# A change to a kernel

A Trainium2 kernel in raw Bass. Each change is traced through the code before it is run; then its result is given, and at the end why.

## The inputs

The reference program's inputs, by name, type and shape:

~~~text
x: float32 [12500, 64]
src: int32 [400000]
dst: int32 [400000]
edge_attr_64: float32 [400000, 64]
edge_type_8: int32 [400000]
node_type_4: int32 [12500]
L0_gnn_W1: float32 [128, 64]
L0_gnn_b1: float32 [64]
L0_gnn_W2: float32 [64, 64]
L0_gnn_b2: float32 [64]
L1_gnn_u: float32 [128, 64]
L1_gnn_W1: float32 [192, 64]
L1_gnn_b1: float32 [64]
L1_gnn_W2: float32 [64, 64]
L1_gnn_b2: float32 [64]
L2_gnn_W_gc: float32 [64, 3]
L2_gnn_b_gc: float32 [1, 3]
L2_gnn_W_lin: float32 [64, 64]
L2_gnn_b_lin: float32 [64]
L3_gnn_Wk: float32 [4, 64, 64]
L3_gnn_Wq: float32 [4, 64, 64]
L3_gnn_Wv: float32 [4, 64, 64]
L3_gnn_Wa: float32 [4, 64, 64]
L3_gnn_rel_att: float32 [4, 8, 16, 16]
L3_gnn_rel_msg: float32 [4, 8, 16, 16]
L3_gnn_rel_pri: float32 [4, 8]
~~~

## The kernel

This version passes the check below. Parts that the changes do not touch are left out, as marked.

~~~python
from contextlib import ExitStack
import concourse.bass as bass
from concourse import mybir
P = 128
SUB = 5
KS = 5
COLS = SUB * KS
F = 64
NB = 7
H, HD, ET, NTY = 4, 16, 8, 4
HR = HD + 1
ROW3 = H * (HR + 1)
AGW = F + 1
KEY = F + 2
# ... lines 15 to 22 left out
I32 = mybir.dt.int32
# ... lines 24 to 31 left out
def rows(table, index):
    return bass.IndirectOffsetOnAxis(ap=index, axis=0)
class Link:
    def __init__(self, eng, sem, base):
        self.eng, self.sem, self.base, self.n = eng, sem, base, 0
    def __call__(self, ins):
        ins.then_inc(self.sem, 1)
        self.n += 1
        self.eng.wait_ge(self.sem, self.base + self.n)
def gnn_program(nc, x, src, dst, attr, etype, ntype, w, out):
    N, E = x.shape[0], src.shape[0]
    J = E // P
    CL = J // SUB
    T = J // COLS
    NG = T * KS
# ... lines 47 to 51 left out
    assert E == P * SUB * CL and T * KS == CL and T % 2 == 1 and NT % NB == 0 and NBAT % 2 == 0 and NBAT >= 4
    NPAIR = T * PER
# ... lines 54 to 57 left out
    perm_d = scratch("perm", (E, KEY))
# ... lines 59 to 70 left out
    with ExitStack() as ctx, ExitStack() as ctx_a, ExitStack() as ctx_e, ExitStack() as ctx_b, ExitStack() as ctx_p, ExitStack() as ctx_0, ExitStack() as ctx_1, ExitStack() as ctx_2:
        def sb(name, shape, dt=F32, stack=ctx):
            return stack.enter_context(nc.sbuf_tensor(name, shape, dt))
        def sem(name):
            return ctx.enter_context(nc.semaphore(name))
# ... lines 76 to 79 left out
        src_i = sb("src_i", [P, SUB, CL + KS], I32)
        t_idx = sb("t_idx", [P, SUB, CL + KS], I32)
        cont = sb("cont", [P, SUB, CL + KS])
        first_i = sb("first_i", [P, SUB], I32)
# ... lines 84 to 88 left out
        iota_i = sb("iota_i", [P, P], I32)
        iota_bf = sb("iota_bf", [P, P], BF16)
        up_bf = sb("up_bf", [P, P], BF16)
        lo_bf = sb("lo_bf", [P, P], BF16)
        marks = sb("marks", [P, 20])
        eps_c = sb("eps_c", [P, 1])
        far_c = sb("far_c", [P, 1])
        deg = sb("deg", [P, NT])
        dmask = sb("dmask", [P, NT])
        rdeg = sb("rdeg", [P, NT])
        start_x = sb("start_x", [P, NT], I32)
        end_x = sb("end_x", [P, NT], I32)
        before_i = sb("before_i", [P, SUB], I32)
        head_x = sb("head_x", [P, SUB], I32)
        joined_x = sb("joined_x", [P, SUB], I32)
        head_n = sb("head_n", [P, SUB])
        apart = sb("apart", [P, SUB])
        dr = sb("dr", [P, NT])
        fj = sb("fj", [P, NC])
        fjp = sb("fjp", [P, NC])
        nt_i = sb("nt_i", [P, NT], I32)
        nmask = sb("nmask", [P, NTY, NT + 1])
        w_ab = sb("w_ab", [F, 2, F])
        b1_0 = sb("b1_0", [P, F])
        b2_0 = sb("b2_0", [P, F])
        w2_0 = sb("w2_0", [P, 2, F])
        w1_1 = sb("w1_1", [P, F])
        w1u_1 = sb("w1u_1", [F, F])
        u_col = sb("u_col", [F, 1])
        b1_1 = sb("b1_1", [F, 1])
        c_1 = sb("c_1", [F, 1])
        w2_1 = sb("w2_1", [F + 1, F])
        w_2 = sb("w_2", [F, F + 3])
        bgc = sb("bgc", [P, 3])
        blin = sb("blin", [P, F])
        w_kvq = sb("w_kvq", [P, NTY // 2, 3 * F])
        w_a3 = sb("w_a3", [F, NTY, F])
        w_rel = sb("w_rel", [P, ET, F])
        pri = sb("pri", [F, H, ET])
        cnt = sb("cnt", [P, NT])
        lo_of = sb("lo_of", [P, NPAIR])
        pair_i = sb("pair_i", [1, 2, NPAIR], I32)
        A = ctx_a
        s_hb = sb("s_hb", [P, SUB, CL + KS], BF16, A)
        d_hi = sb("d_hi", [P, SUB, CL + KS], U8, A)
        d_lo = sb("d_lo", [P, SUB, CL + KS], U8, A)
        zeros = sb("zeros", [P, COLS * F], F32, A)
        at = [sb(f"at{i}", [P, SUB, KS, KEY], F32, A) for i in range(2)]
        st_sh = [sb(f"st_sh{i}", [P, SUB, KS], BF16, A) for i in range(2)]
# ... lines 138 to 143 stand in the diff
        ends = sb("ends", [P, 4, NT], F32, A)
        ends_i = sb("ends_i", [P, NT], I32, A)
        jj = sb("jj", [P, NPAIR], I32, A)
        endT = sb("endT", [NT, 1], F32, A)
        words = side[:].rearrange("p t f -> p (t f)")
        dst_i = words[:, NT * F // 2:NT * F // 2 + SUB * CL].bitcast(I32).rearrange("p (s i) -> p s i", s=SUB)
        same = words[:, NT * F // 4:NT * F // 4 + SUB * CL // 4 + 1].bitcast(U8)[:, 0:SUB * CL].rearrange(
            "p (s i) -> p s i", s=SUB)
        C = ctx_p
        part_i = sb("part_i", [P, SUB, CL], I32, C)
        of_hi = [sb(f"of_hi{i}", [P, CHUNK, HIS], BF16, C) for i in range(2)]
        of_lo = [sb(f"of_lo{i}", [P, CHUNK, LOS], BF16, C) for i in range(2)]
        own_c = sb("own_c", [GRP * HIS, GRP], F32, C)
        own_h = sb("own_h", [GRP * HIS, HIS], F32, C)
        joint = sb("joint", [GRP * HIS, SUB, GRP, LOS], F32, C)
        by_lo = sb("by_lo", [GRP * HIS, SUB, LOS], F32, C)
        by_h = sb("by_h", [GRP * HIS, SUB, HIS * LOS], F32, C)
        C.close()
        joins_i = sb("joins_i", [1, 2, NC], I32, A)
        joins = sb("joins", [1, 2, NC], F32, A)
        rat = sb("rat", [F, ET, F], F32, A)
        xst = sb("xst", [P, NB, F], F32, A)
        bst = [sb(f"bst{i}", [P, NB, F], F32, A) for i in range(2)]
        xTs = [sb(f"xTs{i}", [F, NB, P], F32, A) for i in range(2)]
        oh_s = [sb(f"oh_s{i}", [P, SUB, NT], BF16, A) for i in range(2)]
        oh_lo = [sb(f"oh_lo{i}", [P, SUB, P], BF16, A) for i in range(2)]
        oh_hi = [sb(f"oh_hi{i}", [P, SUB, NT], BF16, A) for i in range(2)]
        prod = [sb(f"prod{i}", [P, SUB, NT], F32, A) for i in range(2)]
        past = sb("past", [NT, NPAIR], F32, A)
        nwork = sb("nwork", [P, 8, NT], F32, A)
        nwork_i = sb("nwork_i", [P, NT], I32, A)
        A.close()
        gi = [sb(f"gi{i}", [P, SUB, KS], I32) for i in range(2)]
        ct = [sb(f"ct{i}", [P, SUB, KS]) for i in range(2)]
        pn = [sb(f"pn{i}", [P, SUB, KS]) for i in range(2)]
        cur = sb("cur", [P, SUB, F])
        zst = sb("zst", [P, SUB, ROW3])
        ar = sb("ar", [P, SUB, H])
        mp = sb("mp", [P, SUB, H])
        dm = [sb(f"dm{i}", [P, 2, SUB, H]) for i in range(2)]
        al = [sb(f"al{i}", [P, SUB, H]) for i in range(2)]
        first_rows = sb("first_rows", [P, SUB, F])
        tails = sb("tails", [P, SUB, 2, H * HR])
        heads = sb("heads", [P, SUB, ROW3])
        hw = sb("hw", [P, 3, SUB, H])
        hc = sb("hc", [P, SUB, H * HR])
        sm = sb("sm", [P, 8, NB])
        s4 = sb("s4", [P, 6, NB, H])
        EDG = ctx_e
        gat = sb("gat", [P, KS, SUB, 2 * F], F32, EDG)
        edge0 = [sb(f"edge0{i}", [P, SUB, KS, F], F32, EDG) for i in range(2)]
        run_sb = [sb(f"run_sb{i}", [P, SUB, KS * ROW3], F32, EDG) for i in range(2)]
        p1 = sb("p1", [P, SUB, F], F32, EDG)
        ub = [sb(f"ub{i}", [P, SUB, F], F32, EDG) for i in range(2)]
        hT = [sb(f"hT{i}", [P, 3, P], F32, EDG) for i in range(2)]
        blk = [sb(f"blk{i}", [P, SUB, KEY], F32, EDG) for i in range(PER)]
        ohb = [sb(f"ohb{i}", [P, SUB, P], F32, ctx_b) for i in range(2)]
        ctx_b.close()
        pr = sb("pr", [P, SUB, F], F32, EDG)
        wm = [sb(f"wm{i}", [P, SUB, H, HR], F32, EDG) for i in range(2)]
        ta = sb("ta", [P, SUB, H, HR], F32, EDG)
        EDG.close()
        r1 = sb("r1", [P, NT, ROW3])
        ya = [sb(f"ya{i}", [P, NB, F]) for i in range(3)]
        yb = [sb(f"yb{i}", [P, NB, F]) for i in range(3)]
        sq = sb("sq", [P, NB, F])
        cT = sb("cT", [P, NB, P])
        N0 = ctx_0
        tailT = sb("tailT", [P, 2, NC], F32, N0)
        fullT = sb("fullT", [P, 2, NC], F32, N0)
        carT = sb("carT", [P, 2, NC + 1], F32, N0)
        N0.close()
        N1 = ctx_1
        comb = [sb(f"comb{i}", [P, NB, 2 * F], F32, N1) for i in range(3)]
        hTn = sb("hTn", [F + 1, NB, P], F32, N1)
        N1.close()
        N2 = ctx_2
        xm = [sb(f"xm{i}", [P, NB, NTY, F], F32, N2) for i in range(2)]
        xmT = [sb(f"xmT{i}", [P, NTY // 2, P], F32, N2) for i in range(2)]
        kvT = [sb(f"kvT{i}", [P, P], F32, N2) for i in range(2)]
        trow = [sb(f"trow{i}", [P, ET, 2 * F], F32, N2) for i in range(2)]
        N2.close()
        sel = sb("sel", [P, NB, NTY, F])
        src_in = sem("sources_in")
        ids_in, w_in, x_in, oob_in = sem("ids_in"), sem("w_in"), sem("x_in"), sem("joins_in")
        pre, prep_m, wprep2, prep_x = sem("pre"), sem("prep_m"), sem("wprep2"), sem("parts_done")
# ... lines 230 to 235 stand in the diff
        a_st, a_col, a_cnt, a_sum, a_base, a_init, a_oh, a_od, a_pos, a_prod, a_adv, a_red, a_idx, a_hist, a_pre, a_done = [
            sem("a_" + n) for n in ("staged", "key_column", "counted", "totals", "base", "start", "onehot", "onehot_dst",
                                    "ranks", "prod", "advance", "hist_step", "index", "hist", "prefix", "indices")]
        a_tab, a_end, a_ctm = sem("a_pair_tables"), sem("a_ends"), sem("a_count_sums")
        a_ld = [sem(f"a_ld{i}") for i in range(2)]
        a_sc = [sem(f"a_scat{i}") for i in range(2)]
        p_ld = [sem(f"p_block{i}") for i in range(PER)]
        p_oh, p_mm, p_ac, p_zero = [sem("p_" + n) for n in ("onehot", "sums", "added", "zeroed")]
        fr, fr_w, scat = sem("first_rows_in"), sem("first_rows_out"), sem("starts_scattered")
        b_p1, b_a, b_s, b_u, b_tr, b_h, b_msg, b_st = [
            sem("b_" + n) for n in ("open", "side", "run", "sum", "tr", "relu", "msg", "staged")]
        c_t1, c_s, c_st = sem("c_keep"), sem("c_run"), sem("c_staged")
        d_q, d_pr, d_ar, d_mp, d_m, d_dm, d_ex, d_wm, d_ta, d_acc, d_st = [
            sem("d_" + n) for n in ("side", "prod", "score", "open", "max", "diff", "exp", "wmsg",
                                    "decay", "acc", "staged")]
        g_in = [sem(f"gat_in{i}") for i in range(KS)]
        e_in = [sem(f"side_in{i}") for i in range(2)]
        r_out = [sem(f"run_out{i}") for i in range(2)]
        k_tl, k_tr, k_ev, k_fu, k_tb, k_row, k_in, k_fix, k_sc = [
            sem("k_" + n) for n in ("tails", "tr", "ev", "full", "trback", "rows", "heads_in", "heads_out", "scan")]
        prv = sem("before_in")
        n_r = [sem(f"n_rows{b}") for b in range(NBAT)]
        n_use, n_v, n_s, n_rt, n_m, n_ev = [{c: sem(f"n{c}_{n}") for c in "123"} for n in
                                            ("used", "dve", "squares", "root", "pe", "act")]
        n_out = {c: sem(f"n{c}_out") for c in "12"}
        tp1, tp2, tp4, tq = sem("t_xT"), sem("t_proj"), sem("t_prod"), sem("t_queries")
        ta1, ta2, ta3, tv = sem("t_xT_sb"), sem("t_kvT_sb"), sem("t_rows"), sem("t_masked")
        t_o = [sem(f"t_out{i}") for i in range(2)]
        ch_pre, ch_k = sem("ch_pre"), sem("ch_k")
        ch_n = {c: sem(f"ch_n{c}") for c in "123"}
        o_out = sem("out_written")
        def run_view(tp, width):
            return run_sb[tp][:, :, 0:KS * width].rearrange("p s (k f) -> p s k f", f=width)
        ZR = 10
        SPREAD = [[0], [1], [2, 3], [4], [5]]
        def tiles_of(tp):
            return (T + 1 - tp) // 2
        def sides(n, t, tp):
            return 16 * n * tiles_of(tp) + t * 8 + (16 if tp == 0 else 8)
        def gathered(eng, n, t, k):
            eng.wait_ge(g_in[k], (n * T + t) * (16 * SUB) + 16 * SUB)
        def scattered(eng, t, tp):
            eng.wait_ge(a_sc[tp], t * (8 * COLS) - (0 if tp == 0 else 8 * COLS))
        def all_scattered(eng):
            for tp in range(2):
                eng.wait_ge(a_sc[tp], 16 * COLS * ((T + 1 - tp) // 2))
# ... lines 282 to 295 left out
        def with_products(eng, body, products):
# ... lines 297 to 299 left out
            for first, last, more in ((2, NBAT - 1, True), (NBAT, T - 2, False)):
# ... lines 301 to 305 left out
            body(T - 1, 0, False)
        def each_iteration(eng, body):
            body(0, 0, True)
            with loop(eng, 1, T - 1, 2) as t:
# ... lines 310 to 337 left out
        def _(sp):
# ... lines 339 to 348 left out
            with nc.allow_non_contiguous_dma("small index rows"):
# ... lines 350 to 354 left out
            def load_attr(t, tp, first):
                if not first:
                    scattered(sp, t, tp)
                for s in range(SUB):
                    sp.dma_start(at[tp][:, s, :, 0:F], chains(attr)[:, s, bass.ds(t * (KS * F), KS * F)].rearrange(
# ... lines 360 to 363 left out
            with nc.allow_non_contiguous_dma("weights and small index rows"):
# ... lines 365 to 377 left out
            with loop(sp, NBAT + 2, T - 1, 2) as t:
                load_attr(t, 0, False)
                load_attr(t + 1, 1, False)
            load_attr(T - 1, 0, False)
            def first_out(n):
                sp.wait_ge(fr, 16 * SUB * (n + 1))
                sp.dma_start(chains(starts_d)[:, :, 0:F], first_rows[:]).then_inc(fr_w, 16)
                sp.wait_ge(fr_w, 16 * (n + 1))
            sp.wait_ge(scat, 16 * NT)
            first_out(0)
            blocks_d = perm_d.rearrange("(b p s) f -> p b s f", p=P, s=SUB)
            def load_block(j, i):
                at_block = sp.value_load(pair_i[0:1, 0, bass.ds(j, 1)], min_val=0, max_val=CL - 1)
                sp.dma_start(blk[i][:].unsqueeze(1), blocks_d[:, bass.ds(at_block, 1)]).then_inc(p_ld[i], 16)
            def edge_io(c, side_done, run_done, run_d, width, with_side):
                def load(t, tp):
                    sp.dma_start(edge0[tp][:].rearrange("p s k f -> p s (k f)"),
                                 chains(starts_d)[:, :, bass.ds(t * (KS * F), KS * F)]).then_inc(e_in[tp], 16)
                def store(t, tp):
                    sp.dma_start(chains(run_d)[:, :, bass.ds(t * (KS * width), KS * width)],
                                 run_view(tp, width).rearrange("p s k f -> p s (k f)")).then_inc(r_out[tp], 16)
                def body(t, tp):
                    if c == "b":
                        for i in range(PER):
                            sp.wait_ge(p_mm, t * PER + (i - PER + 1))
                            load_block(t * PER + i, i)
                    if with_side:
                        sp.wait_ge(side_done, t * KS)
                        load(t + 1, 1 - tp)
                    sp.wait_ge(run_done, t * KS)
                    store(t - 1, 1 - tp)
                if with_side:
                    load(0, 0)
                    load(1, 1)
                if c == "b":
                    for i in range(PER):
                        load_block(i, i)
                with loop(sp, 1, T - 3, 2) as t:
                    body(t, 1)
                    body(t + 1, 0)
                body(T - 2, 1)
                if c == "b":
                    for i in range(PER):
                        sp.wait_ge(p_mm, (T - 1) * PER + (i - PER + 1))
                        load_block((T - 1) * PER + i, i)
                sp.wait_ge(run_done, (T - 1) * KS)
                store(T - 2, 1)
                sp.wait_ge(run_done, T * KS)
                store(T - 1, 0)
# ... lines 427 to 433 stand in the diff
            all_scattered(sp)
            edge_io("b", b_a, b_s, run0, F, True)
            def table_out(c, b, table):
                sp.wait_ge(n_use[c], b + 1)
                sp.dma_start(node_tiles(table)[:, bass.ds(b * NB, NB), :], x_sb[:, bass.ds(b * NB, NB), :]
                             ).then_inc(n_out[c], 16)
            with loop(sp, 0, NBAT) as b:
                table_out("1", b, tab_x2)
            edge_io("c", None, c_s, run2, F, False)
            t_rows = tab_t.rearrange("(t p e) f -> p t (e f)", p=P, e=ET)
            with loop(sp, 0, NBAT - 1, 2) as b0:
                for j in range(2 * NB):
                    n = b0 * NB + j
                    sp.wait_ge(ta3, n * 2 + 4)
                    sp.dma_start(t_rows[:, bass.ds(n, 1), :], trow[j % 2][:].rearrange("p e f -> p (e f)").unsqueeze(1)
                                 ).then_inc(t_o[j % 2], 16)
                    if j % NB == NB - 1:
                        b = b0 + j // NB
                        sp.wait_ge(tq, b + 1)
                        sp.dma_start(node_tiles(tab_q)[:, bass.ds(b * NB, NB), :], side[:, bass.ds(b * NB, NB), :]
                                     ).then_inc(n_out["2"], 16)
            sp.wait_ge(scat, 2 * 16 * NT)
            first_out(1)
            edge_io("d", d_q, d_acc, run3, ROW3, True)
            for b in range(NBAT):
                sp.wait_ge(n_use["3"], b + 1)
                n = NB - (b == NBAT - 1)
                sp.dma_start(node_tiles(out[0:N - LAST, :])[:, b * NB:b * NB + n, :], x_sb[:, b * NB:b * NB + n, :]
                             ).then_inc(o_out, 16)
            sp.dma_start(out[N - LAST:N, :], x_sb[0:LAST, NT - 1, :]).then_inc(o_out, 16)
            sp.wait_ge(o_out, 16 * (NBAT + 1))
        @block.gpsimd
        def _(pool):
            pool.memset(ident[:], 0.0).then_inc(cst_p, 1)
            pool.memset(upper[:], 1.0).then_inc(cst_p, 1)
            pool.iota(head_x[:], [[CL, SUB]], base=-1, channel_multiplier=SUB * CL).then_inc(cst_p, 1)
            pool.iota(iota_i[:], [[1, P]], base=0, channel_multiplier=0).then_inc(cst_p, 1)
            pool.iota(jj[:], [[1, NPAIR]], base=0, channel_multiplier=0).then_inc(cst_p, 1)
            pool.wait_ge(cst_p, 5)
            pool.affine_select(out=ident[:], in_=ident[:], compare_op=ALU.not_equal, fill=1.0, base=0,
                               pattern=[[-1, P]], channel_multiplier=1).then_inc(cst_p, 1)
            pool.affine_select(out=upper[:], in_=upper[:], compare_op=ALU.is_ge, fill=0.0, base=-1,
                               pattern=[[1, P]], channel_multiplier=-1).then_inc(cst_p, 1)
            pool.memset(own_c[:], 1.0).then_inc(cst_c, 1)
            pool.memset(own_h[:], 0.0).then_inc(cst_c, 1)
            pool.wait_ge(cst_c, 2)
            pool.affine_select(out=own_c[:], in_=own_c[:], compare_op=ALU.is_ge, fill=0.0, base=0,
                               pattern=[[-HIS, GRP]], channel_multiplier=1).then_inc(cst_c, 1)
            pool.wait_ge(cst_c, 3)
            pool.affine_select(out=own_c[:], in_=own_c[:], compare_op=ALU.is_ge, fill=0.0, base=HIS - 1,
                               pattern=[[HIS, GRP]], channel_multiplier=-1).then_inc(cst_c, 1)
            for c in range(GRP):
                pool.wait_ge(cst_c, 4 + c)
                pool.affine_select(out=own_h[:], in_=own_h[:], compare_op=ALU.not_equal, fill=1.0, base=-HIS * c,
                                   pattern=[[-1, HIS]], channel_multiplier=1).then_inc(cst_c, 1)
# ... lines 489 to 501 stand in the diff
                pool.wait_ge(table_ready, ready)
                for i in range(SUB):
                    pool.indirect_dma_start(first_rows[:, i, :], None, table, rows(table, first_i[:, i:i + 1])
                                            ).then_inc(fr, 16)
            def to_starts(t):
                pool.indirect_dma_start(starts_d, rows(starts_d, start_x[:, t:t + 1]), side[:, t, :], None,
                                        bounds_check=E - 1, oob_is_err=False).then_inc(scat, 16)
            pool.wait_ge(l_ao, 16)
            pool.wait_ge(a_done, 1)
            pool.wait_ge(e0_z, 16 * T)
            first_of_chains(tab_a, l_ao, 16)
            for t in range(NT):
                to_starts(t)
            for i in range(2):
                pool.wait_ge(l_out[i], 16 + 8 * NBAT)
            def tensor_steps(t, k):
                opened = [i for step in SPREAD[:(k + 2) % KS + 1] for i in step]
                pool.wait_ge(b_msg, t * KS + (k - 3))
                pool.wait_ge(p_mm, t * PER + len(opened) - (PER if k < 3 else 0))
            def gathers(c, table, width, staged, per, used):
                def body(t, tp, first):
                    pool.wait_ge(staged, (t + 1) * per)
                    pool.nop(nofuse=True)
                    for k in range(KS):
                        if c == "b" and not first:
                            tensor_steps(t, k)
                        if c == "d" and not first:
                            pool.wait_ge(d_acc, t * KS + (k - 2))
                        if not first:
                            pool.wait_ge(used, t * KS + (k - 1 if c == "c" else k - KS + 1))
                            pool.nop(nofuse=True)
                        for s in range(SUB):
                            pool.indirect_dma_start(gat[:, k, s, 0:width], None, table,
                                                    rows(table, gi[tp][:, s, k:k + 1])).then_inc(g_in[k], 16)
                each_iteration(pool, body)
            def node_rows(run_d, width, n):
                for tp in range(2):
                    pool.wait_ge(r_out[tp], 16 + 16 * (n + 1) * tiles_of(tp))
                for s in range(SUB):
                    pool.indirect_dma_start(heads[:, s, 0:width], None, run_d, rows(run_d, head_x[:, s:s + 1])
                                            ).then_inc(k_in, 16)
                pool.wait_ge(k_row, n + 1)
                for s in range(SUB):
                    pool.indirect_dma_start(run_d, rows(run_d, joined_x[:, s:s + 1]), heads[:, s, 0:width], None,
                                            bounds_check=E - 1, oob_is_err=False).then_inc(k_fix, 16)
                pool.wait_ge(k_fix, 16 * SUB * (n + 1))
                for t in range(NT):
                    pool.indirect_dma_start(r1[:, t, 0:width], None, run_d, rows(run_d, end_x[:, t:t + 1])
                                            ).then_inc(n_r[t // NB], 16)
            gathers("b", tab_b, F, b_st, 2, b_u)
            node_rows(run0, F, 0)
            pool.wait_ge(n_out["1"], 16 * NBAT)
            gathers("c", tab_x2, F, c_st, 2, c_s)
            node_rows(run2, F, 1)
            pool.wait_ge(fr_w, 16)
            for tp in range(2):
                pool.wait_ge(e_in[tp], 16 * tiles_of(tp))
            for b in range(NBAT):
                pool.wait_ge(tq, b + 1)
                for t in range(b * NB, (b + 1) * NB):
                    to_starts(t)
            first_of_chains(tab_q, n_out["2"], 16 * NBAT)
            for i in range(2):
                pool.wait_ge(t_o[i], 16 + 8 * NT)
            gathers("d", tab_t, 2 * F, d_st, 2, d_wm)
            node_rows(run3, ROW3, 2)
        @block.scalar
        def _(act):
            act.wait_ge(zeroed, ZR)
            def stage_x(b):
                act.activation(xst[:], x_sb[:, bass.ds(b * NB, NB), :], ACT.Copy).then_inc(l_st, 1)
            def products(b, i):
                act.wait_ge(l_tr, b + 1)
                stage_x(b + 1)
                act.activation(xTs[i][:, 0:4, :], pair[0][0:F, 0:512].rearrange("p (c n) -> p c n", c=4),
                               ACT.Copy).then_inc(l_ev, 1)
                act.activation(xTs[i][:, 4:NB, :], pair[0][0:F, 512:512 + (NB - 4) * P]
                               .rearrange("p (c n) -> p c n", n=P), ACT.Copy).then_inc(l_ev, 1)
                act.wait_ge(l_mm, b + 1)
                act.wait_ge(l_out[i], b * 8 + (16 if i == 0 else 8))
                act.activation(bst[i][:], pair[1][:, 0:NB * P].rearrange("p (c n) -> p c n", n=P)[:, :, F:2 * F],
                               ACT.Copy).then_inc(l_b, 1)
            def stage_a(t, tp):
                cs = bass.ds(t * KS, KS)
                act.activation(st_sh[tp][:], s_hb[:, :, cs], ACT.Copy).then_inc(a_st, 1)
                act.activation(st_dh[tp][:], d_hi[:, :, cs], ACT.Copy).then_inc(a_st, 1)
                act.activation(st_dl[tp][:], d_lo[:, :, cs], ACT.Copy).then_inc(a_st, 1)
            def key_column(t, tp):
                act.activation(at[tp][:, :, :, AGW], src_i[:, :, bass.ds(t * KS, KS)], ACT.Copy).then_inc(a_col, 1)
# ... lines 591 to 608 stand in the diff
                act.activation(gi[tp][:], index[:, :, cs], ACT.Copy).then_inc(st, 1)
                if not with_pen:
                    act.activation(ct[tp][:], cont[:, :, cs], ACT.Copy).then_inc(st, 1)
                else:
                    act.activation(pn[tp][:], cont[:, :, cs], ACT.Copy, bias=-FAR, scale=FAR).then_inc(st, 1)
            act.wait_ge(a_done, 1)
            stage("b", b_st, src_i, 0, 0, True)
            def phase_b(t, tp, first):
                for k in range(KS):
                    n = t * KS + k
                    act.wait_ge(b_tr, n + 1)
                    if not (first and k < 2):
                        act.wait_ge(b_msg, n - 1)
                    q = (tp + k) % 2
                    act.activation(hT[q][:, 0:2, :], bank[q][:, 0:256].rearrange("p (c n) -> p c n", c=2),
                                   ACT.Relu).then_inc(b_h, 1)
                    act.activation(hT[q][0:F, 2, :], bank[q][0:F, 256:384], ACT.Relu).then_inc(b_h, 1)
                    if k == 2:
                        if not first:
                            act.wait_ge(b_s, t * KS)
                        stage("b", b_st, src_i, t + 1, 1 - tp, True)
            each_iteration(act, phase_b)
            def root(c, n, lane):
                act.wait_ge(n_s[c], n + 1)
                act.activation(sm[:, lane + 2, :], sm[:, lane + 1, :], ACT.Sqrt, bias=eps_c[:, 0:1], scale=1.0 / F
                               ).then_inc(n_rt[c], 1)
            def node_columns(c, m):
                for i, n, source in ((0, 4, 0), (4, NB - 4, 512)):
                    act.activation(cT[0:m, i:i + n, :], pair[0][0:m, source:source + n * P].rearrange(
                        "p (c n) -> p c n", c=n), ACT.Copy).then_inc(n_ev[c], 1)
            def hidden1(b):
                act.wait_ge(n_m["1"], hidden_made(b))
                for i, n, source in ((0, 4, 0), (4, NB - 4, 512)):
                    act.activation(hTn[0:F, i:i + n, :], pair[1][0:F, source:source + n * P].rearrange(
                        "p (c n) -> p c n", c=n), ACT.Relu, bias=c_1[:, 0:1]).then_inc(n_ev["1"], 1)
            def columns1(b):
                act.wait_ge(n_m["1"], columns_made(b))
                node_columns("1", P)
            def update1(b):
                act.wait_ge(n_m["1"], update_made(b))
                if b >= 3:
                    act.wait_ge(n_use["1"], b - 2)
                act.activation(yb[b % 3][:], bank[0][:, 0:NB * F].rearrange("p (c f) -> p c f", c=NB), ACT.Relu
                               ).then_inc(n_ev["1"], 1)
            root("1", 0, 0)
            columns1(0)
# ... lines 655 to 676 left out
            def evac_xm(n):
                act.wait_ge(tp1, n + 1)
                act.activation(xmT[n % 2][:], bank[0][:, n % 2 * 256:n % 2 * 256 + 256].rearrange("p (a n) -> p a n", a=2),
                               ACT.Copy).then_inc(ta1, 1)
            def evac_kv(n):
                act.wait_ge(tp2, n + 1)
                act.activation(kvT[n % 2][:], bank[1][:, n % 2 * P:n % 2 * P + P], ACT.Copy).then_inc(ta2, 1)
            def evac_rows(n):
                for hb in range(2):
# ... lines 686 to 688 left out
                    act.activation(trow[n % 2][:, :, hb * F:(hb + 1) * F],
                                   pair[1][:, 512 * hb:512 * hb + 512].rearrange("p (e f) -> p e f", e=ET),
                                   ACT.Copy).then_inc(ta3, 1)
# ... lines 692 to 726 left out
            def columns3(b):
                act.wait_ge(n_m["3"], b * 2 + 1)
                for i, n in ((0, 4), (4, NB - 4)):
                    act.activation(cT[0:F, i:i + n, :], bank[i // 4][0:F, 0:n * P].rearrange("p (c n) -> p c n", c=n),
                                   ACT.Copy).then_inc(n_ev["3"], 1)
# ... lines 732 to 737 left out
        def _(pe):
            def transposes(dst_pair, source, m):
                pe.nop(nofuse=True)
# ... lines 741 to 764 left out
            def products(b, i):
                if isinstance(b, int) and b == 0:
# ... lines 767 to 818 left out
            def rows_T(t, tp, k, early):
# ... lines 820 to 824 left out
                pe.nop(nofuse=True)
# ... lines 826 to 859 left out
            messages(T - 1, 0, KS - 1, False)
# ... lines 861 to 904 left out
            def xm_T(n):
# ... lines 906 to 908 left out
                pe.nop(nofuse=True)
# ... lines 910 to 926 left out
            def typed_rows(n):
                pe.wait_ge(ta2, n + 1)
                pe.wait_ge(ta3, n * 2 + 2)
                pe.nop(nofuse=True)
# ... lines 931 to 952 left out
            for b in range(NBAT):
                pe.wait_ge(n_v["3"], b + 1)
                pe.nop(nofuse=True)
# ... lines 956 to 967 left out
        def _(v):
# ... lines 969 to 989 left out
            for i in range(2):
                v.memset(at[i][:, :, :, F:F + 1], 1.0).then_inc(pre, 1)
# ... lines 992 to 1069 left out
                    TS(nmask[:, ty, 0:NT], nt_i[:], float(ty), None, ALU.is_equal).then_inc(wprep2, 1)
                token().then_inc(wprep, 2)
                v.wait_ge(oob_in, 32)
                link(TT(joins[0:1, 0, 1:NC], joins_i[0:1, 0, 1:NC], joins_i[0:1, 1, 0:NC - 1], ALU.is_equal))
                link(TT(joins[0:1, 1, :], joins_i[0:1, 0, :], joins_i[0:1, 1, :], ALU.is_equal))
                link(TT(joins[0:1, 0, :], joins[0:1, 0, :], joins[0:1, 1, :], ALU.mult))
                token().then_inc(wprep, 1)
                v.wait_ge(prep_m, 3)
                TT(w_rel[0:F, :, 0:F].rearrange("p e (h d) -> p e h d", h=H),
                   bank[0][0:F, :].rearrange("p (e h d) -> p e h d", e=ET, h=H),
                   spread(pri[:].rearrange("p h e -> p e h"), HD), ALU.mult).then_inc(wprep, 1)
                TT(c_1[:], bank[1][0:F, 0:1], b1_1[:], ALU.add).then_inc(wprep2, 1)
                link(v.tensor_copy(fj[:], pair[0][:, 0:NC]))
                TS(fjp[:], fj[:], 1.0, FAR, ALU.subtract, ALU.mult).then_inc(wprep, 1)
            def side_rows(b, i):
                if isinstance(b, int):
                    [weights, heads_of_chains][b]()
                v.wait_ge(l_b, b + 1)
                TT(side[:, bass.ds(b * NB, NB), :],
                   pair[1][:, 0:NB * P].rearrange("p (c n) -> p c n", n=P)[:, :, 0:F],
                   spread_mid(b1_0[:], NB), ALU.add).then_inc(l_a, 1)
            v.wait_ge(a_init, 1)
            def compare(t, tp, k, first):
                q = (tp + k) % 2
                n = t * KS + k
                if not (first and k < 2):
                    v.wait_ge(a_adv, n - 1)
                TT(oh_s[q][:], spread_mid(iota_bf[:, 0:NT], SUB), spread(st_sh[tp][:, :, k], NT), ALU.is_equal
                   ).then_inc(a_oh, 1)
                if not (first and k < 2):
                    v.wait_ge(a_red, n - 1)
                TT(oh_lo[q][:], spread_mid(iota_bf[:], SUB), spread(st_dl[tp][:, :, k], P), ALU.is_equal
                   ).then_inc(a_od, 1)
                TT(oh_hi[q][:], spread_mid(iota_bf[:, 0:NT], SUB), spread(st_dh[tp][:, :, k], NT), ALU.is_equal
                   ).then_inc(a_od, 1)
            def positions(t, tp, k, first):
                n = t * KS + k
                q = (tp + k) % 2
                v.wait_ge(a_pos, n + 1)
                if not (first and k < 2):
                    v.wait_ge(a_idx, n - 1)
                TT(prod[q][:], bank[3][:, 0:SUB * NT].rearrange("p (s h) -> p s h", s=SUB), oh_s[q][:], ALU.mult
                   ).then_inc(a_prod, 1)
                v.wait_ge(a_prod, n + 1)
                with nc.allow_low_precision(reason="one whole number of each row is not zero"):
                    v.tensor_reduce(ag_idx[tp][:, k, :], prod[q][:], AX, ALU.add).then_inc(a_idx, 1)
# ... lines 1116 to 1122 stand in the diff
                        positions(t, tp, k - 1, first)
                positions(t, tp, KS - 1, first)
            with_products(v, phase_a, side_rows)
            v.wait_ge(a_hist, 1)
            v.tensor_copy(deg[:], bank[2][:, 0:NT]).then_inc(a_pre, 1)
            v.wait_ge(a_hist, 2)
            W = lambda i: nwork[:, i, :]
            link(v.tensor_copy(W(0), bank[1][:, 0:NT]))
            v.tensor_tensor_scan(W(1), ones[:, 0:NT], W(0), 0.0, ALU.mult, ALU.add).then_inc(ch_pre, 1)
            link.n += 1
            v.wait_ge(ch_pre, link.n)
            link(TT(W(1), W(1), W(0), ALU.subtract))
            link(TT(W(1), W(1), bank[0][:, 0:NT], ALU.add))
            link(TT(W(2), W(1), deg[:], ALU.add))
            link(TS(W(2), W(2), -1.0, 0.0, ALU.add, ALU.max))
            link(v.tensor_copy(end_x[:, 0:NT], W(2)))
            link(TS(W(3), deg[:], 0.0, SKIP, ALU.is_equal, ALU.mult))
            link(TT(start_x[:], W(1), W(3), ALU.add))
            link(TS(dmask[:], deg[:], 1.0, None, ALU.min))
            link(TS(W(4), deg[:], 1.0, None, ALU.max))
            link(v.reciprocal(rdeg[:], W(4)))
            link(TT(dr[:], rdeg[:], dmask[:], ALU.mult))
            U = lambda i: ends[:, i, :]
            link(TS(U(2), U(1), -(NC - 1) / 2.0, 1.0 / NC, ALU.add, ALU.mult))
            link(v.tensor_copy(ends_i[:], U(2)))
            link(v.tensor_copy(U(2), ends_i[:]))
            link(TS(U(2), U(2), float(CL - 1), None, ALU.min))
            TT(U(3), U(2), hcol[:, 0:NT], ALU.add).then_inc(a_end, 1)
            v.wait_ge(a_hist, 3)
            link(v.tensor_copy(endT[:], bank[2][0:NT, 0:1]))
            TS(past[:], jj[0:NT, :], endT[:, 0:1], None, ALU.is_gt).then_inc(a_end, 1)
            v.wait_ge(a_hist, 4)
            link(TS(lo_of[:], pair[0][:, 0:NPAIR], float(P), None, ALU.mult))
            link(TT(past[0:1, :], jj[0:1, :], pair[0][0:1, 0:NPAIR], ALU.subtract))
            link(TS(pair_i[0:1, 0, :], past[0:1, :], float(CL - 1), None, ALU.min))
            TS(pair_i[0:1, 1, :], pair[0][0:1, 0:NPAIR], float(NT - 1), None, ALU.min).then_inc(a_tab, 1)
            v.wait_ge(a_tab, 1)
            all_scattered(v)
            v.wait_ge(a_st, 3 * (T + 1))
            v.wait_ge(a_col, T + 1)
            for i in range(2):
                v.wait_ge(l_out[i], 16 + 8 * NBAT)
            link(v.memset(cnt[:], 0.0))
            link(v.memset(zst[:], 0.0))
            link(v.memset(cur[:], 0.0))
            v.wait_ge(wprep2, NTY + 1)
            token().then_inc(a_done, 1)
            def cols(a, b):
                return a[:, b * NB:(b + 1) * NB]
            def x_rows(b):
                return x_sb[:, b * NB:(b + 1) * NB, :]
            spare = tails[:].rearrange("p s a f -> p (s a f)")[:, 0:NB * F].rearrange("p (c f) -> p c f", c=NB)
            for b in range(NBAT):
                link(TT(spare, spread_mid(b2_0[:], NB), spread(cols(dmask, b), F), ALU.mult))
                link(TT(x_rows(b), x_rows(b), spare, ALU.add))
            def previous(tp, k, width, first):
                if k:
                    return run_view(tp, width)[:, :, k - 1, :]
                return zst[:, :, 0:width] if first else run_view(1 - tp, width)[:, :, KS - 1, :]
            def begin(tp, k):
                return v.copy_predicated(cur[:], spread(pn[tp][:, :, k].bitcast(I32), F), edge0[tp][:, :, k, :])
            def open_max(t, tp, k, first):
                TT(p1[:], previous(tp, k, F, first), spread(pn[tp][:, :, k], F), ALU.add).then_inc(b_p1, 1)
            def run_max(t, tp, k):
                n = t * KS + k
                if k == 0:
                    v.wait_ge(r_out[tp], sides(0, t, tp))
                v.wait_ge(b_msg, n + 1)
                v.wait_ge(b_p1, n + 1)
                TT(run_view(tp, F)[:, :, k, :], p1[:],
                   bank[2 + (tp + k) % 2][:, 0:SUB * F].rearrange("p (s f) -> p s f", s=SUB), ALU.max
                   ).then_inc(b_s, 1)
            v.wait_ge(scat, 16 * NT)
            v.memset(side[:], 0.0).then_inc(p_zero, 1)
            v.wait_ge(p_zero, 1)
            def open_bucket(t, i, first):
                j = t * PER + i
                v.wait_ge(p_ld[i], t * 16 + 16)
                if not (first and i < 2):
                    v.wait_ge(p_mm, j - 1)
                v.scalar_tensor_tensor(ohb[i % 2][:], spread_mid(iota_bf[:], SUB), lo_of[:, bass.ds(j, 1)],
                                       spread(blk[i][:, :, AGW], P), ALU.add, ALU.is_equal).then_inc(p_oh, 1)
            def add_bucket(j, i, first):
                tile = v.value_load(pair_i[0:1, 1, bass.ds(j, 1)], min_val=0, max_val=NT - 1)
                v.wait_ge(p_mm, j + 1)
                if not first:
                    v.wait_ge(p_ac, j)
                TT(side[:, bass.ds(tile, 1), :], side[:, bass.ds(tile, 1), :], pair[i % 2][:, 0:F].unsqueeze(1), ALU.add)
                TT(cnt[:, bass.ds(tile, 1)], cnt[:, bass.ds(tile, 1)], pair[i % 2][:, F:AGW], ALU.add).then_inc(p_ac, 1)
            def phase_b(t, tp, first):
                v.wait_ge(b_st, t * 2 + 2)
                v.wait_ge(e_in[tp], sides(0, t, tp))
                for k in range(KS):
# ... lines 1216 to 1224 left out
                    v.nop(nofuse=True)
# ... lines 1226 to 1240 left out
            add_bucket(T * PER - 1, PER - 1, False)
            v.wait_ge(p_ac, T * PER)
            for k in (KS - 2, KS - 1):
                v.wait_ge(b_s, (T - 1) * KS + k)
                open_max(T - 1, 0, k, False)
                run_max(T - 1, 0, k)
# ... lines 1247 to 1418 left out
            def phase_d(t, tp, first):
# ... lines 1420 to 1422 left out
                for k in range(KS):
# ... lines 1424 to 1428 left out
                    v.nop(nofuse=True)
# ... lines 1430 to 1455 left out
            weigh(T - 1, 0, KS - 1)
            decay(T - 1, 0, KS - 1, False)
            accumulate(T - 1, 0, KS - 1)
# ... lines 1459 to 1491 left out
def kernel(**inputs):
# ... lines 1493 to 1498 left out
    laid["L2_W_lin_T"] = _np.ascontiguousarray(_np.asarray(inputs["L2_gnn_W_lin"]).T)
# ... lines 1500 to 1509 left out
~~~

## The check

Each version is built for the chip and then run in the instruction-level simulator with its race detector on. The run must end, and the outputs must be finite and agree with the reference within bounds. A version can fail by a data race, a semaphore race, a deadlock, NaN or inf, wrong values, a read of memory that it has not written, or a refusal by the build. The simulator fills memory that was never written with NaN and refuses most reads of bytes that still belong to an earlier tile.

## Change 1, to the kernel above

~~~diff
--- before.py
+++ after.py
@@ -138,6 +138,7 @@
         st_dh = [sb(f"st_dh{i}", [P, SUB, KS], BF16, A) for i in range(2)]
         st_dl = [sb(f"st_dl{i}", [P, SUB, KS], BF16, A) for i in range(2)]
         ag_idx = [sb(f"ag_idx{i}", [P, KS, SUB], I32, A) for i in range(2)]
+        sc_idx = [sb(f"sc_idx{i}", [P, KS, SUB], I32, A) for i in range(2)]
         hcol = sb("hcol", [P, P], F32, A)
         cntp = sb("cntp", [P, SUB, NT], F32, A)
         base = sb("base", [P, SUB, NT], F32, A)
@@ -230,6 +231,7 @@
         cst_c = sem("cst_c")
         cst_p, cst_v, zeroed, prep, wprep = sem("cst_p"), sem("cst_v"), sem("zeroed"), sem("prep"), sem("wprep")
         e0_z = sem("starts_zeroed")
+        a_cp = sem("ranks_copied")
         l_st, l_tr, l_ev, l_mm, l_a, l_b, l_ao = [sem("l_" + n) for n in
                                                  ("staged", "tr", "ev", "mm", "a", "b", "a_out")]
         l_out = [sem(f"l_b_out{i}") for i in range(2)]
@@ -427,7 +429,7 @@
                 for tp in range(2):
                     sp.wait_ge(r_out[tp], 16 + 16 * ("bcd".index(c) + 1) * tiles_of(tp))
             sp.wait_ge(a_st, 3 * (T + 1))
-            sp.wait_ge(a_col, T + 1)
+            sp.wait_ge(a_col, T)
             sp.wait_ge(a_tab, 1)
             for i in range(2):
                 sp.wait_ge(l_out[i], 16 + 8 * NBAT)
@@ -489,13 +491,16 @@
             def scatter(t, tp, first):
                 pool.wait_ge(a_ld[tp], t * (8 * SUB) + (16 * SUB if tp == 0 else 8 * SUB))
                 pool.wait_ge(a_col, t + 1)
+                if not first:
+                    pool.wait_ge(a_cp, t + KS)
                 pool.nop(nofuse=True)
                 for k in range(KS):
-                    pool.wait_ge(a_idx, t * KS + (k + 1))
-                    pool.nop(nofuse=True)
+                    if first:
+                        pool.wait_ge(a_cp, k + 1)
+                        pool.nop(nofuse=True)
                     for s in range(SUB):
                         pool.indirect_dma_start(
-                            perm_d, rows(perm_d, ag_idx[tp][:, k, s:s + 1]), at[tp][:, s, k, :], None
+                            perm_d, rows(perm_d, sc_idx[tp][:, k, s:s + 1]), at[tp][:, s, k, :], None
                             ).then_inc(a_sc[tp], 16)
             each_iteration(pool, scatter)
             def first_of_chains(table, table_ready, ready):
@@ -591,18 +596,26 @@
             act.wait_ge(prep, 1)
             stage_a(0, 0)
             key_column(0, 0)
+            stage_a(1, 1)
             act.wait_ge(x_in, 64)
             act.wait_ge(prep_x, 2)
             stage_x(0)
             def phase_a(t, tp, first):
                 act.dma_start(starts_d.rearrange("(p j) f -> p (j f)", p=P)[:, bass.ds(t * (COLS * F), COLS * F)],
                               zeros[:]).then_inc(e0_z, 16)
-                if not first:
-                    act.wait_ge(a_idx, t * KS)
-                stage_a(t + 1, 1 - tp)
-                if not first:
-                    scattered(act, t + 1, 1 - tp)
-                key_column(t + 1, 1 - tp)
+                if first:
+                    for k in range(KS):
+                        act.wait_ge(a_idx, k + 1)
+                        act.activation(sc_idx[tp][:, k, :], ag_idx[tp][:, k, :], ACT.Copy).then_inc(a_cp, 1)
+                    stage_a(t + 2, tp)
+                    return
+                act.wait_ge(a_idx, t * KS + KS)
+                if not isinstance(t, int) or t < T - 1:
+                    stage_a(t + 2, tp)
+                if not isinstance(t, int) or t >= 2:
+                    scattered(act, t, tp)
+                key_column(t, tp)
+                act.activation(sc_idx[tp][:], ag_idx[tp][:], ACT.Copy).then_inc(a_cp, 1)
             with_products(act, phase_a, products)
             def stage(c, st, index, t, tp, with_pen):
                 cs = bass.ds(t * KS, KS)
@@ -1116,7 +1129,7 @@
             def phase_a(t, tp, first):
                 v.wait_ge(a_st, t * 3 + 3)
                 if not isinstance(t, int) or t >= 2:
-                    scattered(v, t, tp)
+                    v.wait_ge(a_cp, t + (KS - 2))
                 for k in range(KS):
                     compare(t, tp, k, first)
                     if k:
~~~

### Trace

1. The diff, hunk by hunk.
- Allocation: `sc_idx` is two I32 tiles `[P, KS, SUB]` on stack A, 5*5*4 = 100 bytes per partition each.
- Semaphores: `a_cp` is added.
- SP: its wait on `a_col` falls from `T + 1` to `T`.
- Pool `scatter`: the `a_idx` waits become `a_cp` waits, and the index operand becomes `sc_idx[tp]`.
- ACT: `stage_a(1, 1)` joins the prologue. `phase_a` stages two tiles ahead, writes the key column of its own tile, and copies `ag_idx` to `sc_idx`.
- Vector `phase_a`: `scattered(v, t, tp)` becomes `a_cp >= t + (KS - 2)`.

2. Allocation and semaphore. The growth is 200 bytes on a stack whose total is not fully printed, so no sum is formed. The printed names come to somewhat under 200 semaphores for a moderate NBAT, and the Trainium skill gives the 256 on the core, of which some are reserved. Nothing printed reports an overflow.

3. Operand legality of the copy. `act.activation(sc_idx[tp][:], ag_idx[tp][:], ACT.Copy)` reads I32 from SBUF and writes I32 to SBUF. The values are edge positions below E. ScalarE computes in fp32, exact below 2^24, and `gi` is already made from an I32 index in the same form. The shapes match: `[P, KS, SUB]` whole, or `[P, SUB]` for one k.

4. Values of `a_cp`. At t=0, `first` is true and five copies raise it 1..5. At t=1 one copy makes it 6, at t=2 it is 7, and at t it is 5 + t. Pool at t=0 waits `k + 1`, which matches slice k. Pool at t=1 waits `t + KS` = 6, at t=2 waits 7, and at T-1 waits T+4, which the last copy supplies. One engine makes every increment, in order.

5. Can Vector overwrite `ag_idx[tp]` too early? At t=2 it waits `a_cp >= 5`: the five copies of tile 0. At t=3 it waits 6: the copy of tile 1. At t the value t+3 equals 5 + (t-2). The slot is free by then. Tiles 0 and 1 use fresh slots, so they need no wait.

6. Can ACT overwrite `sc_idx[tp]` while Pool's DMAs still read it? At t=2, `scattered(act, t, tp)` waits `a_sc[0] >= 2*200 - 0` = 400, which is 25 DMAs times 16, all of tile 0. At t=3 it waits 600 - 200 = 400 on `a_sc[1]`, all of tile 1. The key column and the copy both follow that wait. The full count means that the data has landed, so the read of the indices is over.

7. Staging buffers. `stage_a(2, 0)` in ACT phase 0 comes after `a_idx >= 5`, hence after rank reduction 4 of tile 0, which followed the PE result of the last compare. For t >= 1, `a_idx >= t*KS + KS` precedes `stage_a(t + 2, tp)`. Vector's `a_st >= t*3 + 3` counts three per stage in order: before phase 0 it is 6, after phase 0 it is 9, so tile 2 finds its 9. No staging slot is overwritten live.

8. Total of `a_st`. Stages 0 and 1 come from the prologue. Phases 0 through T-2 give stages 2 through T, and phase T-1 skips. That is T+1 stages, so `3 * (T + 1)` is met on SP and Vector. Stage T reads columns T*KS to CL+KS, inside the tile.

9. The early `stage_a(1, 1)` now precedes `x_in` and `prep_x`. Does `prep >= 1` cover columns KS..2*KS of `s_hb`, `d_hi` and `d_lo`? The writers are in omitted lines, so this stays open. The same wait already guards columns 0..KS.

10. Could ACT's new wait for `a_idx` of its own tile block `products`? ACT phase t now needs Vector and PE to finish tile t. Vector's phase needs `a_st` (already ahead) and `a_cp` of tile t-2 (already given). The body of PE's phase and its placement of `products` are omitted, so a circular wait there cannot be judged.

11. Total of `a_col`. The only printed increment is in `key_column`. Before, the prologue's call plus one per phase (T phases) made T+1. Now the prologue writes tile 0. Phase 0 takes the `first` branch and returns without calling it, and phases 1..T-1 call it once each. The total is 1 + (T-1) = T. Pool's `a_col >= t + 1` is met for every t: at t=1 the call in phase 1 gives 2, and at T-1 it gives T. SP's wait was lowered to T and is met.

12. Who else waits on `a_col`? Vector, after `all_scattered(v)`: `v.wait_ge(a_st, 3 * (T + 1))` and then `v.wait_ge(a_col, T + 1)`. No hunk touches that line; the last hunk ends inside Vector's `phase_a`, well before it. Could the T+1st increment come later from ACT? After `with_products(act, phase_a, products)` ACT defines `stage` and meets `act.wait_ge(a_done, 1)`. `key_column` is not called again in the printed phase-b text, and `a_done` comes from Vector's `token().then_inc(a_done, 1)`, which stands behind the wait for `a_col`.

13. The cycle with values: `a_col` stops at T, Vector waits for T+1, and `a_done` stays 0. ACT is stuck at `a_done >= 1`. Pool stops at `pool.wait_ge(a_done, 1)` before the first-row gathers and `to_starts`, so `scat` stays 0. SP stops at `scat >= 16*NT`. Nothing can move. Step 11's matching of the former total with T+1 also rules out a hidden increment in the unchanged code, since the old waits would then not have been the exact total that SP's edit mirrors.

14. Weighing. The slot reuse and the copied indices hold by their counts. The early stage in step 9 and the omitted PE order in step 10 are possible faults only. Vector's stale `a_col` target fails on every schedule, once the sorting phase has ended. The forecast is a hang on that wait.

Verdict before the run: it deadlocks (chance of passing: 3 in 100).

### Result

The version deadlocked.

~~~text
DeadlockException: Deadlock detected!
simulate(): machine quiescent with 11 timeline(s) still parked — deadlock:
  The program has branches, so an instruction said to be still to come may never run.
  Core 0: DVE is stuck at I-10748 (EventSemaphore, just before kernel.py:1178): a_key_column (Sem127) is 125 and must be >= 126. Everything found on this core that adds to it has run; ACT I-4344 (Activation, kernel.py:595) is the last in program order.
  Core 0: PE is stuck at I-7137 (EventSemaphore, just before kernel.py:840): a_indices (Sem141) is 0 and must be >= 1. DVE I-10756 (Memset, kernel.py:987) would add 1, but comes 5 instructions after I-10748, where DVE is stuck.
  Core 0: ACT is stuck at I-4347 (Activation, kernel.py:622): a_indices (Sem141) is 0 and must be >= 1. DVE I-10756 (Memset, kernel.py:987) would add 1, but comes 5 instructions after I-10748, where DVE is stuck.
  Core 0: PL is stuck at I-1545 (EventSemaphore, just before kernel.py:509): a_indices (Sem141) is 0 
~~~

## Trying a fix

Steps 11 to 13 found this fault: DVE is stuck with `a_key_column` at 125, which is T, needing 126, the stale `T + 1`; PE, ACT and PL wait behind it for `a_indices`. Vector's target must become T, as on SP. The message is cut at PL.

~~~diff
--- before.py
+++ after.py
@@ -1173,5 +1173,5 @@
             all_scattered(v)
             v.wait_ge(a_st, 3 * (T + 1))
-            v.wait_ge(a_col, T + 1)
+            v.wait_ge(a_col, T)
             for i in range(2):
                 v.wait_ge(l_out[i], 16 + 8 * NBAT)
~~~

ACT makes exactly T increments of `a_col`, so Vector's wait is met and `a_done` can be raised. The wait still covers the last key column. The sorting phase has already run to its end, which speaks against a circular wait in steps 9 and 10. What remains is a fault in the phases behind `a_done`, or wrong ranks that only the outputs would show; the change leaves those phases almost untouched, so a pass is likely. Chance of passing: 93 in 100.

The patched version passed the check.

The run confirms that the target T lets the program end with outputs within bounds; the patched version was not run on a chip. The patch cures the fault and gives up no ordering and no part of the change. The forecast speaks of "a circular wait in steps 9 and 10": only step 10 raises one, and step 9 asks whether `prep` covers the staged columns. The printed code shows no other stale target.

## Why change 1 failed

A wait for at least a count can pass only if the increments that run before it passes add up to that count; the rule follows from the semaphore itself. Before the change, the prologue's call of `key_column` plus one call in each phase supplied Vector's full target. A chip would hang too: the wait is for an increment that does not exist, and the Trainium skill's page on debugging hangs names unsatisfiable semaphore waits as a usual cause. The chip was not run.

The trace in hindsight. Steps 11 to 13 decided it. The counts for `a_cp` (5 + t), `a_sc` (400 at t = 2 and t = 3) and `a_st` (3 * (T + 1)) recount correctly. Step 2's "somewhat under 200 semaphores" is a guess over unprinted constants; the build did succeed. Steps 9 and 10 rested on left-out lines. The message settles step 10, since the last key column was written and Vector had passed `all_scattered(v)`. The patched version, which keeps the early `stage_a(1, 1)`, shows no fault from step 9 in the simulator. Step 13 claims too much where it says that the old targets rule out a hidden increment: a wait for at least a count also passes when the total is larger. Its conclusion holds by the message, which says that everything found that adds to `a_key_column` has run.

To carry over. When a change alters how many times a semaphore is incremented, recount its total and check every wait on it in every engine's program, above all where the diff already lowers the same target on one engine.
